# A change to a kernel

A Trainium2 kernel in raw Bass. Each change is traced through the code before it is run; then its result is given, and at the end why.

## The inputs

From the reference program:

~~~python
kernel_name = 'mk_pixart_seq_d4_seqx_r4_77e580'
~~~

The reference program's inputs, by name, type and shape:

~~~text
x: float32 [4, 1024, 256]
cond_1024: float32 [4, 256]
ctx_1024: float32 [4, 77, 256]
mask_BxS2_ik0: int32 [4, 77]
L0_xcond_ln_gamma: float32 [256]
L0_xcond_ln_beta: float32 [256]
L0_xcond_Wq: float32 [256, 256]
L0_xcond_Wk: float32 [256, 256]
L0_xcond_Wv: float32 [256, 256]
L0_xcond_router_W: float32 [768, 3]
L0_xcond_router_b: float32 [3]
L0_xcond_e_w1: float32 [3, 768, 512]
L0_xcond_e_b1: float32 [3, 512]
L0_xcond_e_w2: float32 [3, 512, 256]
L0_xcond_e_b2: float32 [3, 256]
L0_xcond_gate_w1: float32 [768, 256]
L0_xcond_gate_b1: float32 [256]
L0_xcond_gate_w2: float32 [256, 256]
L0_xcond_gate_b2: float32 [256]
L0_xcond_out_w: float32 [256, 256]
L0_xcond_out_b: float32 [256]
L1_xcond_ln1_g: float32 [256]
L1_xcond_ln1_b: float32 [256]
L1_xcond_ln3_g: float32 [256]
L1_xcond_ln3_b: float32 [256]
L1_xcond_ln2_g: float32 [256]
L1_xcond_ln2_b: float32 [256]
L1_xcond_sa_wq: float32 [256, 256]
L1_xcond_sa_bq: float32 [256]
L1_xcond_sa_wk: float32 [256, 256]
L1_xcond_sa_bk: float32 [256]
L1_xcond_sa_wv: float32 [256, 256]
L1_xcond_sa_bv: float32 [256]
L1_xcond_sa_wo: float32 [256, 256]
L1_xcond_sa_bo: float32 [256]
L1_xcond_ca_wq: float32 [256, 256]
L1_xcond_ca_bq: float32 [256]
L1_xcond_ca_wk: float32 [256, 256]
L1_xcond_ca_bk: float32 [256]
L1_xcond_ca_wv: float32 [256, 256]
L1_xcond_ca_bv: float32 [256]
L1_xcond_ca_wo: float32 [256, 256]
L1_xcond_ca_bo: float32 [256]
L1_xcond_tp_w: float32 [256, 768]
L1_xcond_tp_b: float32 [768]
L1_xcond_w1: float32 [256, 1024]
L1_xcond_b1: float32 [1024]
L1_xcond_w2: float32 [1024, 256]
L1_xcond_b2: float32 [256]
L2_xcond_adaln_w: float32 [256, 1536]
L2_xcond_adaln_b: float32 [1536]
L2_xcond_qkv_w: float32 [256, 768]
L2_xcond_qkv_b: float32 [768]
L2_xcond_sa_proj_w: float32 [256, 256]
L2_xcond_sa_proj_b: float32 [256]
L2_xcond_q_w: float32 [256, 256]
L2_xcond_q_b: float32 [256]
L2_xcond_kv_w: float32 [256, 512]
L2_xcond_kv_b: float32 [512]
L2_xcond_ca_proj_w: float32 [256, 256]
L2_xcond_ca_proj_b: float32 [256]
L2_xcond_fc1_w: float32 [256, 1024]
L2_xcond_fc1_b: float32 [1024]
L2_xcond_fc2_w: float32 [1024, 256]
L2_xcond_fc2_b: float32 [256]
L3_xcond_Wq: float32 [256, 256]
L3_xcond_bq: float32 [256]
L3_xcond_Wkv: float32 [256, 512]
L3_xcond_bkv: float32 [512]
L3_xcond_Wp: float32 [256, 256]
L3_xcond_bp: float32 [256]
L3_xcond_Wss_q: float32 [256, 512]
L3_xcond_bss_q: float32 [512]
L3_xcond_Wss_kv: float32 [256, 512]
L3_xcond_bss_kv: float32 [512]
~~~

## The kernel

This version passes the check below. Parts that the changes do not touch are left out, as marked.

~~~python
from contextlib import ExitStack
import concourse.bass as bass
from concourse import mybir
F32 = mybir.dt.float32
F32R = mybir.dt.float32r
I32 = mybir.dt.int32
ACT = mybir.ActivationFunctionType
ALU = mybir.AluOpType
AX = mybir.AxisListType
P = 128
B, N, D, S = 4, 1024, 256, 77
KC = D // P
NT = N // P
HALF = 512
NH = N // HALF
TPH = HALF // P
HEADS, HD = 16, 16
GH = 4
GROUPS = HEADS // GH
SP_ = S + 1
E, RH = 3, 512
SW = SP_ + E
RM = E * RH // P
GM = D // P
# ... lines 25 to 33 stand in the diff
SCALE = HD ** -0.5
COLS = [("L0_ln_gamma", 2), ("L0_ln_beta", 2), ("L0_e_b1", RM), ("L0_gate_b1", GM),
        ("L1_ln1_g", 2), ("L1_ln1_b", 2), ("L1_ln3_g", 2), ("L1_ln3_b", 2), ("L1_ln2_g", 2), ("L1_ln2_b", 2),
# ... lines 37 to 39 left out
COL, NCOL = {}, 0
# ... lines 41 to 47 left out
class Marks:
    def __init__(self, known=None):
        self.known, self.count, self.at, self.bank = known, {}, {}, {}
        self.start, self.now = {}, None
    def add(self, sem, step=None, by=1):
        self.count[sem.name] = self.count.get(sem.name, 0) + by
        if step is not None:
            assert (sem.name, self.now, step) not in self.at, step
            self.at[sem.name, self.now, step] = self.count[sem.name]
        return by
# ... lines 58 to 64 left out
    def upto(self, loop, it, sem, steps):
        if self.known is None:
            return it + 1
        k = self.known
        if not steps:
            return k.start[loop, it, sem.name]
        return max(k.at[sem.name, (loop, it) if (sem.name, (loop, it), step) in k.at else None, step] for step in steps)
    def put(self, step, bank):
        self.bank[self.now, step] = bank
    def where(self, step):
        return 0 if self.known is None else self.known.bank[self.now, step]
MODULES = [("L1sa", "self"), ("L1ca", "cross"), ("L1mlp", "mlp"), ("L2sa", "self"), ("L2ca", "cross"), ("L2mlp", "mlp"),
           ("L3ca", "cross")]
KIND = dict(MODULES)
def pass_schedule():
# ... lines 80 to 84 left out
    def self_lead(tag):
        first = tag == "L1sa"
        put(tag, ("T", 0), *[("load",)] * first, ("P", "q", 0, 0), ("P", "k", 0, 0), ("N", 1), ("T", 1),
# ... lines 88 to 93 stand in the diff
                    maxima += [("A", g, n, t, j) for i in range(2) for t in range(TPH) for j in (i, 2 + i)]
                    maxima += [("both", g, n, TPH - 1)]
                    last = [("M", g, n)]
                    continue
# ... lines 98 to 112 stand in the diff
            while taken < len(maxima) and (maxima[taken][0] != "A" or sum(m[0] == "A" for m in maxima[:taken]) < upto):
                put(tag, maxima[taken])
# ... lines 115 to 121 left out
        end = len(units)
# ... lines 123 to 158 left out
    def cross_lead(tag, before):
        first, then = projections("q", 0)
# ... lines 161 to 185 left out
        last = maxima[24:] + [("M", 0, 1)]
# ... lines 187 to 210 left out
    def mlp(tag, follow):
# ... lines 212 to 219 left out
    for i, (tag, kind) in enumerate(MODULES):
        follow = MODULES[i + 1][0] if i + 1 < len(MODULES) else None
        before = MODULES[i - 1][0] if i and MODULES[i - 1][1] == "self" else None
# ... lines 223 to 231 left out
PASS = pass_schedule()
# ... lines 233 to 237 left out
def stacked(e, lo, hi):
    return slice(STACK * e + lo, STACK * e + hi)
# ... lines 240 to 242 left out
def stacks_for(tag, engine, g, n, j):
    cross = KIND[tag] == "cross"
    pairs, halves = ((2 * g, 2 * g + 1), (0,)) if cross else ((2 * g + j // 2,), (j % 2,))
    return [(tag,) + stack for k in PASS if k[:2] == (tag, "K") for _, pair, stack, by in stack_pairs(*k[2:])
            if by == engine and pair in pairs and (k[5] in halves if k[3] == "k" else k[5] == n)]
def constant_rows(row):
    import numpy as np
# ... lines 250 to 261 stand in the diff
                    for row in places[part]:
                        for d in range(HD):
                            out[(2 * pp + e) * HD + d, SEL[which] + part * (PAIRS // KC) + pp, STACK * e + row + d] = 1.0
    return out
def build(nc, T, M):
    ctx = ExitStack()
    with ctx:
        at = [16512]
        def place(name, shape, dt=F32, offset=None):
            size = 4
            for d in shape[1:]:
                size *= d
            size = -(-size // 32) * 32
            if offset is None:
                offset = at[0]
                at[0] += size
            return nc.alloc_sbuf_tensor_at(name, shape, dt, offset=offset)
        def sem(name):
            return ctx.enter_context(nc.semaphore(name))
# ... lines 281 to 286 stand in the diff
        W2h = place("W2h", [P, FM, D], F32R, offset=behind + 4 * KC * FF)
        hTl = place("hTl", [P, KC, N], F32R, offset=behind + 4 * KC * FF + 4 * FM * D)
        assert behind + 4 * KC * FF + 4 * FM * D + 4 * KC * N <= at[0]
        hidh = place("hidh", [P, NH, FM, HALF], F32R, offset=r1)
        r1_end, at[0] = at[0], r1
# ... lines 292 to 302 left out
        at[0] = r1_end
        r2 = at[0]
        probs = place("probs", [P, 4, GH, HALF])
        r2_end, at[0] = at[0], r2
        qh = place("qh", [P, KC, N], F32R)
        ql = place("ql", [P, KC, N], F32R)
# ... lines 309 to 314 stand in the diff
        at[0] = r2
        hidh0 = place("hidh0", [P, 2, 4, HALF], F32R)
        hidl0 = place("hidl0", [P, 2, 4, HALF], F32R)
        assert at[0] <= r2_end
        at[0] = r2
# ... lines 320 to 325 left out
        at[0] = r2_end
# ... lines 327 to 336 left out
        whole = place("whole", [P, 4, HALF], offset=at[0] - 4 * NT * D)
# ... lines 338 to 344 left out
        wT = place("wT", [P, N], offset=at[0] - 4 * N)
        sg = place("sg", [P, 2, 2, D])
        mrow = place("mrow", [P, N], offset=at[0] - 4 * N)
# ... lines 348 to 353 stand in the diff
        sskv = place("sskv", [P, KC, 2 * D], offset=at[0] - 4 * (RM * P + D + E + 5))
        W2ol = place("W2ol", [P, RM, D], F32R)
        kv0T = place("kv0T", [P, 2 * KC, SP_])
# ... lines 357 to 361 left out
        at[0] = after_slots
        xin = place("xin", [P, NT, D])
        ident = place("ident", [P, P])
        sel = place("sel", [P, NSEL + 1, P], F32R)
        cols = place("cols", [P, NCOL])
# ... lines 367 to 387 left out
        row = [rows_now[:, i * D:(i + 1) * D] for i in range(6)]
        grow, rrow = row[0], row[1]
        st = small[:, 0:6 * NT].rearrange("p (t k) -> p t k", k=6)
        mv = small[:, 48:48 + 2 * NT].rearrange("p (t k) -> p t k", k=2)
        ve, rstd, nhalf = small[:, 64:72], small[:, 72:80], small[:, 80:88]
        zero = small[:, 88:89]
        nmx, es, rc4 = small[:, 102:110], small[:, 110:118], small[:, 118:126]
        lg = place("lg", [P, NT, E])
        qs_rows, ks_rows = (cols[:, COL[n]:COL[n] + 1] for n in ("qs_rows", "ks_rows"))
        rc = place("rc", [P, TPH * GH])
        rmx, rs, rrs = place("rmx", [P, NT]), place("rs", [P, NT]), place("rrs", [P, NT])
        mods = place("mods", [P, 16])
# ... lines 400 to 404 left out
        ps = ctx.enter_context(nc.psum_tensor("ps", [P, 8, HALF], F32))
# ... lines 406 to 409 left out
        W1 = slot[2][:].rearrange("p (c n) -> p c n", c=KC)
        W2 = slot[3][:].rearrange("p (c n) -> p c n", c=FM)
        mm_done, act_done, dve_done, pool_done = sem("mm_done"), sem("act_done"), sem("dve_done"), sem("pool_done")
        constants_loaded = sem("constants_loaded")
        experts_loaded = {name: sem(f"experts_{name}_loaded") for name in ("kv", "q", "fold", "tokens", "in", "out")}
        xin_loaded, residual_loaded, conditions_loaded = sem("xin_loaded"), sem("residual_loaded"), sem("conditions_loaded")
        slot_loaded = [sem(f"slot{i}_loaded") for i in range(4)]
# ... lines 417 to 422 stand in the diff
        block = ctx.enter_context(nc.Block())
        def col(name, c):
            return cols[:, COL[name] + c:COL[name] + c + 1]
        ATT = {
# ... lines 427 to 437 left out
        SLOT_OF.update(L1mlp=slot_loaded[2], L2mlp=slot_loaded[2])
# ... lines 439 to 448 left out
        ROWS_AT = {"sa_bo": 0, "ca_bo": 1, "b2": 2, "g_sa": 3, "sa_proj_b": 4, "g_ff": 5, "fc2_b": 6}
        OUTPUT_OF = {"sa_bo": (("L1_sa_bv", 0), 0), "sa_proj_b": (("L2_qkv_b", 4), 1)}
        LOADED = 16
# ... lines 452 to 457 stand in the diff
        def whole_of(name):
            same_half = [k for k in PASS if k[:2] == name[:2] and k[4] == name[4]]
            i = same_half.index(name)
            return 2 * name[4] + i % 2, same_half[i - 2] if i >= 2 else None
# ... lines 462 to 464 left out
        def _(sp):
            sp.dma_start(ident[:], T["ident"]).then_inc(constants_loaded, LOADED)
            sp.dma_start(router[:], wide(T["router_W"])).then_inc(constants_loaded, LOADED)
            sp.dma_start(cols[:], T["cols"]).then_inc(constants_loaded, LOADED)
            sp.dma_start(rows[:], T["rows"]).then_inc(constants_loaded, LOADED)
            sp.dma_start(eb2T[:], wide(T["e_b2T"])).then_inc(constants_loaded, LOADED)
            sp.dma_start(sel_in[:], T["sel"]).then_inc(constants_loaded, LOADED)
# ... lines 472 to 492 left out
            sp.wait_ge(mm_done, M.upto("blocks", 0, mm_done, ()))
            sp.wait_ge(pool_done, M.upto("blocks", 0, pool_done, ()))
            for k, n in enumerate(("wq", "wk", "wv", "wo")):
                sp.dma_start(w256(0, k), wide(T[f"L1_sa_{n}"])).then_inc(slot_loaded[0], M.add(slot_loaded[0], ("L1sa", k), LOADED))
            for it in M.passes("blocks"):
                def upto(sem, *steps):
                    return M.upto("blocks", it, sem, steps)
# ... lines 500 to 502 left out
                sp.wait_ge(pool_done, upto(pool_done))
                sp.dma_start(rows_now[:, 0:5 * D], T["rows_of"][it][:, 0:5 * D].to_broadcast([P, 5 * D])
                             ).then_inc(rows_loaded, M.add(rows_loaded, None, LOADED))
                r = ROW["ca_proj_b"]
                sp.dma_start(row[5][:], T["rows"][r:r + 1, :].to_broadcast([P, D])).then_inc(rows_loaded, M.add(rows_loaded, "first", LOADED))
# ... lines 508 to 515 stand in the diff
                        sp.wait_ge(act_done, upto(act_done, (tag,) + step))
                        for e in range(2):
                            sp.dma_start(qs[stacked(e, MAXROW, MAXROW + 1), 0:w // 2, n * HALF:(n + 1) * HALF].bitcast(F32),
                                         mrow[e:w:2, z * HALF:(z + 1) * HALF]
                                         ).then_inc(maxima_stacked[0][n], M.add(maxima_stacked[0][n], (tag, e), LOADED))
                def send_maxima(tag, g, n, t):
                    z, landed = maxima_of(tag, g, n)[0], maxima_stacked[g][n]
                    sp.wait_ge(dve_done, upto(dve_done, (tag, "both", g, n, t)))
                    at_column = n * HALF + t * P
                    for j in range(GH):
# ... lines 526 to 533 stand in the diff
                        elif kind == "M":
                            z, landed = maxima_of(tag, g, n)[0], maxima_stacked[g][n]
                            sp.wait_ge(act_done, upto(act_done, (tag, "M", g, n)))
                            for j in range(GH):
                                sp.dma_start(qs[stacked(j % 2, MAXROW, MAXROW + 1), 2 * g + j // 2, half].bitcast(F32),
                                             mrow[TPH * j:TPH * (j + 1), z * HALF:z * HALF + P]
                                             ).then_inc(landed, M.add(landed, (tag, j - GH + 2), LOADED))
                        elif kind == "O" and g < GROUPS - 1:
                            sp.wait_ge(act_done, upto(act_done, (tag, "O", g, n)))
# ... lines 543 to 547 left out
                            if (g, n) == (0, 0):
                                sp.wait_ge(pool_done, upto(pool_done, *[k for k in PASS if k[:2] == (tag, "P")]))
# ... lines 550 to 556 left out
                        elif kind == "W":
                            sp.wait_ge(weights_stored[n], upto(weights_stored[n], (tag, g)))
                            if g == 2:
                                sp.wait_ge(pool_done, upto(pool_done, (tag, "Q", 1, n)))
# ... lines 561 to 565 left out
                sp.wait_ge(pool_done, upto(pool_done, ("row", "L1sa")))
                sp.dma_start(xin[:], T["x0"][it + 1].rearrange("(t p) d -> p t d", p=P)).then_inc(x_loaded, M.add(x_loaded, None, LOADED))
                sp.wait_ge(mm_done, upto(mm_done, ("L1sa", "o", 3)))
                sp.dma_start(w256(0, 0, 768), wide(T["L2_qkv_w"])).then_inc(slot_loaded[0], M.add(slot_loaded[0], ("L2sa", 0), LOADED))
                sp.dma_start(w256(0, 3), wide(T["L2_sa_proj_w"])).then_inc(slot_loaded[0], M.add(slot_loaded[0], ("L2sa", 3), LOADED))
                stack_maxima("L1ca")
                sp.wait_ge(mm_done, upto(mm_done, ("L1ca", "o", 3)))
# ... lines 573 to 582 stand in the diff
                             ).then_inc(rows_loaded, M.add(rows_loaded, None, LOADED))
                sp.dma_start(row[2][:], T["rows"][r:r + 1, :].to_broadcast([P, D])).then_inc(rows_loaded, M.add(rows_loaded, "second", LOADED))
                send_outputs("L2sa")
                sp.wait_ge(mm_done, upto(mm_done, ("L2sa", "o", 3)))
                for k, n in enumerate(("wq", "wk", "wv", "wo")):
                    sp.dma_start(w256(0, k), wide(T[f"L1_sa_{n}"])).then_inc(slot_loaded[0], M.add(slot_loaded[0], None, LOADED))
                stack_maxima("L2ca")
                sp.wait_ge(mm_done, upto(mm_done, ("L2mlp", "up", NH - 1, FM - 1)))
                sp.dma_start(w256(2, 0), wide(T["L3_Wq"])).then_inc(slot_loaded[2], M.add(slot_loaded[2], ("L3ca", 0), LOADED))
                sp.dma_start(w256(2, 1, 512), wide(T["L3_Wkv"])).then_inc(slot_loaded[2], M.add(slot_loaded[2], ("L3ca", 1), LOADED))
                sp.dma_start(w256(2, 3), wide(T["L3_Wp"])).then_inc(slot_loaded[2], M.add(slot_loaded[2], ("L3ca", 3), LOADED))
                stack_maxima("L3ca")
        @block.tensor
        def _(pe):
            owner = {}
            ring = [0]
            def mm(out, lhsT, rhs, start=True, stop=True):
                return pe.matmul(out, lhsT, rhs, start=start, stop=stop)
# ... lines 601 to 697 left out
                def upto(sem, *steps):
                    return M.upto("experts", it, sem, steps)
# ... lines 700 to 804 left out
            for it in M.passes("blocks"):
# ... lines 806 to 809 left out
                def upto(sem, *steps):
                    return M.upto("blocks", it, sem, steps)
                weights_used, entered, scored = set(), set(), set()
                for name in PASS:
# ... lines 814 to 816 left out
                    if tag in ATT:
                        _, wq, wk, wv, wo, *_ = ATT[tag]
                        src = {"L3ca": kvT}.get(tag, ctxT if cross else hT)
# ... lines 820 to 851 left out
                        rings["single"] += 1
                        return (2 + rings["single"] % 4,)
# ... lines 854 to 860 stand in the diff
                        for c in range(KC):
                            b, banks = small()
                            _, act_was, dve_was = take((ln, "T", n, c), act=(ln, "hT", n, c), banks=banks)
# ... lines 864 to 870 left out
                    if kind == "cT":
                        b, banks = small()
                        _, act_was, dve_was = take(name, act="kvT", banks=banks)
# ... lines 874 to 877 left out
                    elif kind == "P":
                        which, c, n = step[1:]
                        w, rows_in, kn = (wq, hT, HALF) if which == "q" else (wk, src, SP_ if cross else HALF)
# ... lines 881 to 886 left out
                    elif kind == "V":
# ... lines 888 to 891 left out
                        for i in range(1 if cross else 2):
                            t = 2 * t2 + i
                            for k in range(KC):
# ... lines 895 to 901 stand in the diff
                        stacks = stack_pairs(who, which, c, n)
                        pe.wait_ge(pool_done, upto(pool_done, (tag, "P", which, c, n)))
# ... lines 904 to 906 left out
                        for pp, pair, stack, by in stacks:
                            b, act_was, dve_was = take((tag,) + stack, banks=single(), **{by: (tag,) + stack})
                            banks.append(b)
# ... lines 910 to 921 stand in the diff
                        g, n, t, j = step[1:]
                        a, banks = small()
                        _, act_was, dve_was = take(name, dve=name, banks=banks)
                        pe.wait_ge(act_done, upto(act_done, *stacks_for(tag, "act", g, n, j), *act_was))
                        pe.wait_ge(dve_done, upto(dve_done, *stacks_for(tag, "dve", g, n, j), *dve_was))
                        tt = slice((TPH * n + t) * P, (TPH * n + t + 1) * P)
                        if cross:
                            for pair in (2 * g, 2 * g + 1):
# ... lines 930 to 938 stand in the diff
                        z, w, _, _ = maxima_of(tag, g, n)
                        a, banks = small()
                        _, act_was, dve_was = take(name, act=name, banks=banks)
                        pe.wait_ge(act_done, upto(act_done, *act_was))
                        last = (tag, "A", GROUPS - 1, n, TPH - 1, 0) if cross else (tag, "both", g, n, TPH - 1)
                        pe.wait_ge(dve_done, upto(dve_done, last, *dve_was))
# ... lines 945 to 949 left out
                    elif kind == "S":
# ... lines 951 to 953 left out
                        if cross:
                            b = 2 + 2 * (rings["wide"] % 2)
                            rings["wide"] += 1
                            _, act_was, dve_was = take(name, act=name, banks=(b, b + 1))
# ... lines 958 to 962 left out
                        half = slice(n * HALF, (n + 1) * HALF)
                        if cross:
                            for e in range(2):
# ... lines 966 to 972 stand in the diff
                        full = (tag, "PV", g, n, kt)
                        u = buffer_of(full)
# ... lines 975 to 980 left out
                        elif kt == 0 and (kind == "PVh" or not halved):
                            out = (tag, "O", g, n)
                            _, act_was, dve_was = take(full, banks=(7,), **{"dve" if by_dve(*out) else "act": out})
                            pe.wait_ge(dve_done, upto(dve_done, *dve_was))
                        pe.wait_ge(act_done, upto(act_done, (tag, "S", g, n, kt, GH - (2 if cross else 1)), (tag, "V", 0 if cross else kt // 2), *act_was))
# ... lines 986 to 990 left out
                    elif kind == "OT":
                        g, n = step[1:]
                        a, banks = small()
                        _, act_was, dve_was = take(name, dve=(tag, "tok", g, n), banks=banks)
# ... lines 995 to 1000 left out
                    elif kind == "aT":
                        n, c = step[1:]
                        a, banks = small()
                        _, act_was, dve_was = take(name, banks=banks, **{"dve" if by_dve(*name) else "act": name})
# ... lines 1005 to 1020 left out
                    elif kind == "o":
                        t2 = step[1]
                        a, banks = small()
                        _, act_was, dve_was = take(name, dve=(tag, "x", t2), banks=banks)
# ... lines 1025 to 1047 left out
        def _(act):
# ... lines 1049 to 1112 left out
                def upto(sem, *steps):
                    return M.upto("experts", it, sem, steps)
# ... lines 1115 to 1171 left out
            GELU = {"L1mlp": (ACT.Gelu, "L1_b1"), "L2mlp": (ACT.Gelu_apprx_tanh, "L2_fc1_b")}
            for it in M.passes("blocks"):
                def upto(sem, *steps):
                    return M.upto("blocks", it, sem, steps)
                for name in PASS:
# ... lines 1177 to 1179 left out
                    if tag in ATT:
                        bq, bk, bv = ATT[tag][5:]
                    if kind == "load":
                        load_conditions(it, "blocks")
                        act.dma_start(mi[:], T["mask"][it]).then_inc(conditions_loaded, M.add(conditions_loaded, None, LOADED))
# ... lines 1185 to 1193 left out
                    elif kind == "cT":
# ... lines 1195 to 1197 left out
                        for c in range(KC):
                            act.activation(kvT[:, c, 0:S], ps[:, b, c * S:(c + 1) * S], ACT.Identity, bias=mod3[:, 6 + c:7 + c],
                                           scale=mod3[:, 4 + c:5 + c]).then_inc(act_done, M.add(act_done, ("kvT", c)))
                            act.activation(kvT[:, c, S:SP_], ps[:, b, (c + 1) * S - 1:(c + 1) * S], ACT.Identity, bias=mod3[:, 6 + c:7 + c],
# ... lines 1202 to 1211 stand in the diff
                                       bias=col(bias[0], bias[1] + c)).then_inc(act_done, M.add(act_done, name))
                    elif kind == "V":
                        t2, i = step[1], 1 if cross else 2
                        src = ps[0:kw, M.where(name), 0:i * D].rearrange("p (i h d) -> p i h d", i=i, d=HD)
                        act.wait_ge(mm_done, upto(mm_done, name))
                        act.activation(v[0:kw, 2 * t2:2 * t2 + i, :, 0:2 * HD:2], src, ACT.Copy).then_inc(act_done, M.add(act_done, name))
                    elif kind == "K":
                        which, n = step[2], step[4]
                        for _, pair, stack, by in stack_pairs(*step[1:]):
# ... lines 1221 to 1226 left out
                            elif cross:
                                if tag != "L3ca":
                                    act.wait_ge(dve_done, upto(dve_done, (tag, "zero")))
# ... lines 1230 to 1235 left out
                    elif kind == "M":
                        g, n = step[1:]
                        z, w, _, _ = maxima_of(tag, g, n)
                        act.wait_ge(mm_done, upto(mm_done, name))
                        k, m = (w, HALF) if cross else (TPH * GH, P)
                        act.activation(mrow[0:k, z * HALF:z * HALF + m], ps[0:k, M.where(name), 0:m], ACT.Copy
                                       ).then_inc(act_done, M.add(act_done, name))
# ... lines 1243 to 1248 stand in the diff
                        else:
                            src, dst = ps[:, M.where(name), :], probs[:, u % 4, j, :]
# ... lines 1251 to 1257 left out
                    elif kind == "O" and not cross and not by_dve(*name):
                        g, n = step[1:]
                        act.wait_ge(mm_done, upto(mm_done, (tag, "PV", g, n, NT - 1)))
                        if g:
                            act.wait_ge(outputs_moved[n], upto(outputs_moved[n], (tag, g - 1)))
                            act.wait_ge(sums_moved[n], upto(sums_moved[n], (tag, g - 1, GH - 1)))
# ... lines 1264 to 1272 left out
                    elif kind == "up":
                        n, m = step[1:]
                        func, bias = GELU[tag]
# ... lines 1276 to 1288 left out
        def _(dve):
            def stats(upto, tag, t, src):
                dve.bn_stats(st[:, t, :], src[:, t, :]).then_inc(dve_done, M.add(dve_done, (tag, "st", t)))
# ... lines 1292 to 1299 left out
            def normalise(upto, tag, h, src):
                dve.wait_ge(pool_done, upto(pool_done, (tag, "rstd", h)))
                for t in range(TPH * h, TPH * h + TPH):
                    dve.tensor_scalar(tok[:, t, :], src[:, t, :], mv[:, t, 0:1], rstd[:, t:t + 1], ALU.subtract, ALU.mult
                                      ).then_inc(dve_done, M.add(dve_done, (tag, "xh", t)))
            dve.memset(nhalf, -0.5)
            dve.memset(zero, 0.0)
            dve.wait_ge(constants_loaded, 6 * LOADED)
            dve.tensor_copy(a0[:, :, SP_:], router[:, 0:KC, :])
            dve.tensor_copy(sel[:], sel_in[:]).then_inc(dve_done, M.add(dve_done))
            dve.wait_ge(dve_done, 1)
            def before(sem, *steps):
# ... lines 1312 to 1317 left out
            for i in range(RM // 2):
                dve.wait_ge(act_done, before(act_done, ("W2oh", i)))
                part = slice(2 * i, 2 * i + 2)
                dve.tensor_tensor(W2ol[:, part, :], ps[:, M.where(("W2o", i)), :].rearrange("p (i d) -> p i d", i=2), W2oh[:, part, :].bitcast(F32),
                                  ALU.subtract).then_inc(dve_done, M.add(dve_done, ("W2ol", i)))
# ... lines 1323 to 1334 left out
            for i, parts in enumerate(MODULATED):
                dve.wait_ge(mm_done, before(mm_done, ("modulated", i)))
                b = M.where(("modulated", i))
                for j, (w, n, names) in enumerate(parts):
                    src, at_row = ps[0:B, b, j * D:(j + 1) * D], ROWS_AT[names[-1]]
# ... lines 1340 to 1359 left out
                def upto(sem, *steps):
                    return M.upto("experts", it, sem, steps)
# ... lines 1362 to 1465 left out
                def upto(sem, *steps):
                    return M.upto("blocks", it, sem, steps)
# ... lines 1468 to 1590 left out
        def _(pool):
# ... lines 1592 to 1609 left out
                def upto(sem, *steps):
                    return M.upto("experts", it, sem, steps)
# ... lines 1612 to 1622 left out
            for it in M.passes("blocks"):
                def upto(sem, *steps):
                    return M.upto("blocks", it, sem, steps)
                for name in PASS:
# ... lines 1627 to 1643 left out
                        pool.tensor_tensor(x[:], xin[:] if tag == "L1sa" else x[:], row[ROW_OF[tag]][:].unsqueeze(1).to_broadcast([P, NT, D]), ALU.add
                                           ).then_inc(pool_done, M.add(pool_done, ("row", tag)))
                    elif kind == "Q":
# ... lines 1647 to 1650 left out
                        both = hT[r, g // 2, n * HALF:(n + 1) * HALF]
                        pool.tensor_tensor(both, both, weights(n, r), ALU.mult).then_inc(pool_done, M.add(pool_done, name))
                    elif kind == "T" and KIND[tag] == "mlp":
                        split_tokens(upto, ln, hTl, step[1])
                    elif kind == "up":
                        n, m = step[1:]
                        pool.wait_ge(act_done, upto(act_done, name))
                        pool.tensor_tensor(hidl[:, n, m, :], hid[:, n, m, :], hidh[:, n, m, :].bitcast(F32), ALU.subtract
                                           ).then_inc(pool_done, M.add(pool_done, name))
                    elif kind == "split":
                        w, hi, lo, loaded = (W1, W1h, W1l, slot_loaded[2]) if step[1] == "W1" else (W2, W2h, W2l, slot_loaded[3])
                        pool.wait_ge(loaded, upto(loaded, tag))
                        if step[1] == "W1":
                            before = MODULES[[m for m, _ in MODULES].index(tag) - 2][0]
                            pool.wait_ge(mm_done, upto(mm_done, (before, "S", GROUPS - 1, NH - 1, NT - 1, GH - 1)))
                        pool.tensor_tensor(hi[:], w, zero.unsqueeze(2).to_broadcast(w.shape), ALU.add).then_inc(pool_done, M.add(pool_done, name + ("hi",)))
                        pool.wait_ge(pool_done, upto(pool_done, name + ("hi",)))
# ... lines 1668 to 1677 stand in the diff
    import numpy as np
    import concourse.bacc as bacc
    from concourse.bass_utils import run_bass_kernel_spmd
    def given(name):
        for full in (name, name.replace("_", "_xcond_", 1)):
            if full in inputs:
                return np.asarray(inputs[full])
        raise KeyError(name)
# ... lines 1686 to 1692 stand in the diff
    rows = np.stack([given("L0_out_b"), given("L0_gate_b2"), given("L1_sa_bo"), tp_b[0], tp_b[1], tp_b[2], given("L1_ca_bo"),
                     given("L1_b2"), given("L2_sa_proj_b"), ada[2], ada[5], given("L2_ca_proj_b"), given("L2_fc2_b"),
                     given("L3_bp"), router_b])
    ctx, cond, mask = given("ctx_1024"), given("cond_1024"), given("mask_BxS2_ik0")
    twice = np.concatenate([ctx, ctx[:, S - 1:S]], axis=1)
    arrays = {
# ... lines 1699 to 1703 left out
    for n in ("L0_Wk", "L0_Wv", "L0_e_w1", "L0_gate_w1", "L0_gate_w2", "L0_out_w", "L1_sa_wq", "L1_sa_wk", "L1_sa_wv",
              "L1_sa_wo", "L1_ca_wq", "L1_ca_wk", "L1_ca_wv", "L1_ca_wo", "L1_tp_w", "L1_w1", "L1_w2", "L2_adaln_w", "L2_qkv_w",
# ... lines 1706 to 1711 stand in the diff
        T = {n: nc.dram_tensor(f"in_{n}", a.shape, mybir.dt.from_np(a.dtype), kind="ExternalInput").ap() for n, a in arrays.items()}
        T["x0"] = nc.dram_tensor("x_after_block0", (B + 1, N, D), F32, kind="Internal").ap()
# ... lines 1714 to 1724 left out
~~~

## The check

Each version is built for the chip and then run in the instruction-level simulator with its race detector on. The run must end, and the outputs must be finite and agree with the reference within bounds. A version can fail by a data race, a semaphore race, a deadlock, NaN or inf, wrong values, a read of memory that it has not written, or a refusal by the build. The simulator fills memory that was never written with NaN and refuses most reads of bytes that still belong to an earlier tile. The race detector takes semaphore waits and drains, with what follows from them, as order. Queue order serves between TensorE's matmuls and transposes, except in the row-tile case below; on another engine it does not order a compute instruction's write after an earlier compute instruction's read, whatever the distance. It also counts as data races, when nothing orders them, two engines on one PSUM bank and 32-partition quadrant, reads included; two matmuls from different row tiles of one tiling mode into one bank and quadrant; and two Pool instructions in which different Q7 cores both read or both write the same 16 partitions, the cores being counted from each operand's start partition. A wait on an engine's compute instruction covers its earlier compute instructions. Most reads of SBUF or PSUM bytes last written under another tensor's name are refused, padding included.

## Change 1, to the kernel above

~~~diff
--- before.py
+++ after.py
@@ -25,9 +25,11 @@
 FF = 4 * D
 FM = FF // P
 STACK = 64
-MAXROW = 32
-MASKROW = 33
+MAXROW = 48
+MASKROW = 49
+PLACES = {"q": ((0, 16), (32,)), "k": ((0, 32), (16,))}
 PAIRS = HEADS // 2
+PROBS_KEPT = 2
 NSEL = 2 * 2 * (PAIRS // KC)
 SEL = {"q": 0, "k": NSEL // 2}
 MASKED = -1.0e30
@@ -88,6 +90,7 @@
             ("K", "dd--", "q", 0, 0), ("K", "aa--", "k", 0, 0), *[("mask",)] * first)
     def self_attention(tag, follow):
         maxima, last = [], []
+        moves = [("X", 2, which, e) for e in range(2) for which in "qk"]
         for g in range(GROUPS):
             for n in range(NH):
                 if (g, n) == (0, 0):
@@ -98,15 +101,15 @@
                 for t in range(TPH):
                     maxima += [("A", g, n, t, 0)] + last + [("A", g, n, t, j) for j in range(1, GH)]
                     last = [("both", g, n, t)]
+                    if g < 2:
+                        last += moves[:2]
+                        moves = moves[2:]
         maxima += last
-        def pair_of(which, c, n, first, who="a"):
-            return ("K", 2 * who + "--" if first else "--" + 2 * who, which, c, n)
-        beside = {2: [("P", "k", 0, 1)], 4: [("P", "q", 0, 1)], 6: [("V", 0), pair_of("k", 0, 1, True)],
-                  8: [pair_of("q", 0, 0, False)], 9: [pair_of("k", 0, 0, False)], 10: [("P", "q", 1, 0)], 11: [pair_of("k", 0, 1, False)],
-                  12: [("P", "k", 1, 0), pair_of("q", 0, 1, True)], 13: [pair_of("q", 0, 1, False)], 14: [("P", "q", 1, 1)],
-                  15: [pair_of("q", 1, 0, True, "A")], 16: [("P", "k", 1, 1)], 17: [pair_of("q", 1, 0, False, "A"), pair_of("k", 1, 0, True, "A")],
-                  18: [pair_of("k", 1, 0, False, "A"), pair_of("q", 1, 1, True, "A")],
-                  19: [pair_of("q", 1, 1, False, "A"), pair_of("k", 1, 1, True, "A")], 20: [pair_of("k", 1, 1, False, "A"), ("add",)]}
+        def pair_of(which, n):
+            return ("K", "aa--", which, 0, n)
+        beside = {2: [("P", "k", 0, 1)], 4: [("P", "q", 0, 1)], 6: [pair_of("k", 1)], 8: [pair_of("q", 1)],
+                  9: [("X", 1, which, e) for e in range(2) for which in "qk"] + [("V", 0)], 11: [("P", "q", 1, 0)], 13: [("P", "k", 1, 0)],
+                  15: [("P", "q", 1, 1)], 17: [("P", "k", 1, 1), ("add",)]}
         taken = 0
         def more(upto):
             nonlocal taken
@@ -250,12 +253,20 @@
     out = np.zeros((P, 1), np.float32)
     out[[row, STACK + row]] = 1.0
     return out
+def heads_apart(a, blocks):
+    import numpy as np
+    columns = np.arange(a.shape[-1])
+    for block in range(blocks):
+        for first, heads in ((P // 2, GH), (P, 2 * GH)):
+            at = block * D + first
+            columns[at:at + heads * HD] = at + np.arange(heads * HD).reshape(heads, HD).T.ravel()
+    return a[..., columns]
 def selections():
     import numpy as np
     out = np.zeros((P, NSEL + 1, P), np.float32)
     for pp in range(PAIRS // KC):
         out[2 * HD * pp, NSEL, [MASKROW, STACK + MASKROW]] = 1.0
-    for which, places in (("q", ((0, 16), (48,))), ("k", ((0, 48), (16,)))):
+    for which, places in PLACES.items():
         for part in range(2):
             for pp in range(PAIRS // KC):
                 for e in range(2):
@@ -281,6 +292,7 @@
         r1 = at[0]
         qs = place("qs", [P, PAIRS, N], F32R)
         ks = place("ks", [P, PAIRS, N], F32R)
+        moved_to = {"q": place("qs_moved", [P, PAIRS, N], offset=r1), "k": place("ks_moved", [P, PAIRS, N], offset=r1 + 4 * PAIRS * N)}
         kz = place("kz", [P, PAIRS, 2, SP_], F32R, offset=at[0] - 4 * PAIRS * N)
         behind = at[0] - 4 * PAIRS * N + 4 * PAIRS * 2 * SP_ + 4 * 32
         W1h = place("W1h", [P, KC, FF], F32R, offset=behind)
@@ -309,6 +321,8 @@
         kh = place("kh", [P, KC, N], F32R)
         kl = place("kl", [P, KC, N], F32R)
         assert at[0] <= r2_end
+        kept = {(which, 0): [place(f"{which}0{part}", [P, N], F32R, offset=r2 + 4 * (PROBS_KEPT * GH * HALF + (2 * i + k) * N))
+                             for k, part in enumerate("hl")] for i, which in enumerate("qk")}
         at[0] = r2
         hidl = place("hidl", [P, NH, FM, HALF], F32R, offset=r2)
         hid = place("hid", [P, NH, FM, HALF])
@@ -348,6 +362,8 @@
         W1l = place("W1l", [P, KC, FF], F32R, offset=at[0] + 2 * 4 * 2048)
         W2l = place("W2l", [P, FM, D], F32R, offset=at[0] + 3 * 4 * 2048)
         hTl0 = place("hTl0", [P, KC, N], F32R, offset=at[0])
+        kept.update({(which, 1): [place(f"{which}1{part}", [P, N], F32R, offset=at[0] + 4 * (2 * 2048 + (2 * i + k) * N))
+                                  for k, part in enumerate("hl")] for i, which in enumerate("qk")})
         slot = [place(f"slot{i}", [P, 2048]) for i in range(4)]
         after_slots, at[0] = at[0], at[0] - 3 * 4 * 2048
         u0 = place("u0", [P, RM * P + D + E])
@@ -417,6 +433,7 @@
         modulation_loaded, conditions4_loaded, modulation_stored = sem("modulation_loaded"), sem("conditions4_loaded"), sem("modulation_stored")
         mods_loaded, rows_loaded, x_loaded = sem("mods_loaded"), sem("rows_loaded"), sem("x_loaded")
         maxima_stacked = [[sem(f"maxima_{g}_{n}_stacked") for n in range(NH)] for g in range(GROUPS)]
+        group_moved, heads_moved = sem("group_moved"), sem("heads_moved")
         outputs_moved, sums_moved = ([sem(f"{what}_{n}_moved") for n in range(NH)] for what in ("outputs", "sums"))
         weights_stored, weights_spread = ([sem(f"weights_{n}_{what}") for n in range(NH)] for what in ("stored", "spread"))
         x_stored, out_stored = sem("x_stored"), [sem(f"out{t2}_stored") for t2 in range(4)]
@@ -452,6 +469,14 @@
         def wide(src):
             return src.rearrange("(c p) n -> p c n", p=P)
         UNITS = {tag: [k for k in PASS if k[:2] == (tag, "PV")] for tag in ATT}
+        def parts_of(tag, which, c):
+            hi, lo = (qh, ql) if which == "q" else (kh, kl)
+            return kept[which, c] if KIND[tag] == "self" else (hi[:, c], lo[:, c])
+        def heads_of(tag, which, part, e):
+            c, first = (0, P // 2) if part == 1 else (1, 0)
+            dst, pairs = moved_to[which], slice(PAIRS // KC // 2, PAIRS // KC) if part == 1 else slice(PAIRS // KC, PAIRS)
+            return [(dst[stacked(e, row, row + HD), pairs, :], tile[first + e:P:2, :].bitcast(F32))
+                    for tile, rows_at in zip(parts_of(tag, which, c), PLACES[which]) for row in rows_at]
         def buffer_of(name):
             tag, _, g, n, kt = name[:5]
             return UNITS[tag].index((tag, "PV", g, n, kt)) % 4
@@ -508,8 +533,6 @@
                 sp.dma_start(mods[:], T["mods_of"][it]).then_inc(mods_loaded, M.add(mods_loaded, "mods", LOADED))
                 for k, n in enumerate(("wq", "wk", "wv", "wo")):
                     sp.dma_start(w256(1, k), wide(T[f"L1_ca_{n}"])).then_inc(slot_loaded[1], M.add(slot_loaded[1], ("L1ca", k), LOADED))
-                sp.dma_start(W1, wide(T["L1_w1"])).then_inc(slot_loaded[2], M.add(slot_loaded[2], "L1mlp", LOADED))
-                sp.dma_start(W2, wide(T["L1_w2"])).then_inc(slot_loaded[3], M.add(slot_loaded[3], "L1mlp", LOADED))
                 def stack_maxima(tag):
                     for n in range(NH):
                         z, w, _, step = maxima_of(tag, 0, n)
@@ -526,8 +549,27 @@
                         sp.dma_start(qs[stacked(j % 2, MAXROW, MAXROW + 1), 2 * g + j // 2, at_column:at_column + P].bitcast(F32),
                                      mx[:, z, 0, TPH * j + t:TPH * j + t + 1]
                                      ).then_inc(landed, M.add(landed, (tag, j - GH + 2) if t == TPH - 1 else None, LOADED))
+                def send_heads(tag, part, which, e):
+                    moved, c = group_moved if part == 1 else heads_moved, part - 1
+                    end = (tag, part) if (which, e) == ("k", 1) else None
+                    for n in range(NH):
+                        sp.wait_ge(pool_done, upto(pool_done, (tag, "P", which, c, n)))
+                    if which == "k":
+                        pairs = slice(PAIRS // KC // 2, PAIRS // KC) if part == 1 else slice(PAIRS // KC, PAIRS)
+                        sp.dma_start(moved_to["k"][stacked(e, MAXROW, MAXROW + 1), pairs, :], T["ones"][:, 0:(pairs.stop - pairs.start) * N]
+                                     ).then_inc(moved, M.add(moved, None, LOADED))
+                    for i, (dst, src) in enumerate(heads_of(tag, which, part, e)):
+                        sp.dma_start(dst, src).then_inc(moved, M.add(moved, end if i == 2 else None, LOADED))
+                    if part == 2 and end:
+                        sp.wait_ge(heads_moved, upto(heads_moved, end))
+                        for dst, s, name in (W1, 2, {"L1sa": "L1_w1", "L2sa": "L2_fc1_w"}[tag]), (W2, 3, {"L1sa": "L1_w2", "L2sa": "L2_fc2_w"}[tag]):
+                            then = tag[:2] + "mlp"
+                            sp.dma_start(dst, wide(T[name])).then_inc(slot_loaded[s], M.add(slot_loaded[s], then, LOADED))
                 def send_outputs(tag):
-                    for _, kind, g, n, *rest in [k for k in PASS if k[0] == tag and k[1] in ("both", "M", "O", "R", "W")]:
+                    for _, kind, g, n, *rest in [k for k in PASS if k[0] == tag and k[1] in ("both", "M", "O", "R", "W", "X")]:
+                        if kind == "X":
+                            send_heads(tag, g, n, *rest)
+                            continue
                         half, rows_of = slice(n * HALF, (n + 1) * HALF), slice(g % 2 * (P // 2), (g % 2 + 1) * (P // 2))
                         if kind == "both" and (g, n) != (0, 0):
                             send_maxima(tag, g, n, rest[0])
@@ -573,10 +615,6 @@
                 sp.dma_start(w256(1, 0), wide(T["L2_q_w"])).then_inc(slot_loaded[1], M.add(slot_loaded[1], ("L2ca", 0), LOADED))
                 sp.dma_start(w256(1, 1, 512), wide(T["L2_kv_w"])).then_inc(slot_loaded[1], M.add(slot_loaded[1], ("L2ca", 1), LOADED))
                 sp.dma_start(w256(1, 3), wide(T["L2_ca_proj_w"])).then_inc(slot_loaded[1], M.add(slot_loaded[1], ("L2ca", 3), LOADED))
-                sp.wait_ge(mm_done, upto(mm_done, ("L1mlp", "up", NH - 1, FM - 1)))
-                sp.dma_start(W1, wide(T["L2_fc1_w"])).then_inc(slot_loaded[2], M.add(slot_loaded[2], "L2mlp", LOADED))
-                sp.wait_ge(mm_done, upto(mm_done, ("L1mlp", "o", 3)))
-                sp.dma_start(W2, wide(T["L2_fc2_w"])).then_inc(slot_loaded[3], M.add(slot_loaded[3], "L2mlp", LOADED))
                 sp.wait_ge(pool_done, upto(pool_done, ("row", "L1mlp")))
                 r = ROW["bp"]
                 sp.dma_start(rows_now[:, 0:2 * D], T["rows_of"][it][:, 5 * D:7 * D].to_broadcast([P, 2 * D])
@@ -854,7 +892,7 @@
                     if kind in ("P", "V") and tag not in weights_used:
                         weights_used.add(tag)
                         pe.wait_ge(SLOT_OF[tag], upto(SLOT_OF[tag], LAST_LOAD[tag]))
-                    if kind in ("begin", "load", "mask", "N", "add", "O", "R", "W", "Q", "both", "zero", "context", "out", "split"):
+                    if kind in ("begin", "load", "mask", "N", "add", "O", "R", "W", "Q", "both", "zero", "context", "out", "split", "X"):
                         continue
                     if kind == "T":
                         n = step[1]
@@ -895,7 +933,7 @@
                                 ins = mm(ps[0:kw, b, i * D:(i + 1) * D], src[:, k, t * P:t * P + kw], wv[:, k, :], k == 0, k == KC - 1)
                     elif kind == "K":
                         who, which, c, n = step[1:]
-                        hi, lo = (qh, ql) if which == "q" else (kh, kl)
+                        hi, lo = parts_of(tag, which, c)
                         kn = SP_ if cross and which == "k" else HALF
                         part = slice(n * HALF, n * HALF + kn)
                         masked = tag == "L1ca" and which == "k"
@@ -910,12 +948,12 @@
                             pe.wait_ge(act_done, upto(act_done, *act_was))
                             pe.wait_ge(dve_done, upto(dve_done, *dve_was))
                             r = slice(0, P) if who.isupper() else slice(2 * HD * pp, 2 * HD * (pp + 1))
-                            mm(ps[:, b, 0:kn], sel[r, SEL[which] + pp, :], hi[r, c, part], True, False)
+                            mm(ps[:, b, 0:kn], sel[r, SEL[which] + pp, :], hi[r, part], True, False)
                         for (pp, pair, stack, by), b in zip(stacks, banks):
                             r = slice(0, P) if who.isupper() else slice(2 * HD * pp, 2 * HD * (pp + 1))
                             if masked:
                                 mm(ps[:, b, 0:kn], sel[r, NSEL, :], mrowb[r], False, False)
-                            mm(ps[:, b, 0:kn], sel[r, SEL[which] + PAIRS // KC + pp, :], lo[r, c, part], False, True
+                            mm(ps[:, b, 0:kn], sel[r, SEL[which] + PAIRS // KC + pp, :], lo[r, part], False, True
                                ).then_inc(mm_done, M.add(mm_done, (tag,) + stack))
                         continue
                     elif kind == "A":
@@ -930,9 +968,13 @@
                                 o = pair % 2 * 2 * SP_
                                 ins = mm(ps[:, a, o:o + 2 * SP_], qs[:, pair, tt], kz[:, pair])
                         else:
+                            if g == 1:
+                                pe.wait_ge(group_moved, upto(group_moved, (tag, 1)))
+                            elif g > 1:
+                                pe.wait_ge(heads_moved, upto(heads_moved, (tag, 2)))
                             pair, i = 2 * g + j // 2, j % 2
                             for e in range(2):
-                                r = stacked(e, 0, STACK)
+                                r = stacked(e, 0, MAXROW)
                                 ins = mm(ps[:, a + e, :], qs[r, pair, tt], ks[r, pair, i * HALF:(i + 1) * HALF])
                     elif kind == "M":
                         g, n = step[1:]
@@ -966,7 +1008,7 @@
                                 r = stacked(e, 0, STACK) if n * GROUPS + g >= 2 else slice(0, P)
                                 ins = mm(ps[0:kw, b + e, :], kz[r, h // 2, e, 0:kw], qs[r, h // 2, half])
                         else:
-                            r = stacked(h % 2, 0, STACK)
+                            r = stacked(h % 2, 0, MAXROW + 1)
                             ins = mm(ps[:, b, :], ks[r, h // 2, kt * P:(kt + 1) * P], qs[r, h // 2, half])
                     elif kind in ("PV", "PVh"):
                         g, n, kt = step[1:]
@@ -1202,10 +1244,10 @@
                                            scale=mod3[:, 4 + c:5 + c]).then_inc(act_done, M.add(act_done, "kvT" if c == KC - 1 else ("kvT2", c)))
                     elif kind == "P":
                         which, c, n = step[1:]
-                        hi, bias, kn = (qh, bq, HALF) if which == "q" else (kh, bk, SP_ if cross else HALF)
+                        hi, (bias, kn) = parts_of(tag, which, c)[0], (bq, HALF) if which == "q" else (bk, SP_ if cross else HALF)
                         w, used = whole_of(name)
                         act.wait_ge(mm_done, upto(mm_done, name))
-                        act.activation(hi[:, c, n * HALF:n * HALF + kn], ps[:, M.where(name), 0:kn], ACT.Identity, bias=col(bias[0], bias[1] + c))
+                        act.activation(hi[:, n * HALF:n * HALF + kn], ps[:, M.where(name), 0:kn], ACT.Identity, bias=col(bias[0], bias[1] + c))
                         if used:
                             act.wait_ge(pool_done, upto(pool_done, used))
                         act.activation(whole[:, w, 0:kn], ps[:, M.where(name), 0:kn], ACT.Identity,
@@ -1243,6 +1285,8 @@
                     elif kind == "S":
                         g, n, kt, j = step[1:]
                         u = UNITS[tag].index((tag, "PV", g, n, kt))
+                        if not cross and (u, j) == (PROBS_KEPT, 0):
+                            act.wait_ge(group_moved, upto(group_moved, (tag, 1)))
                         act.wait_ge(mm_done, upto(mm_done, name, *UNITS[tag][max(u - 4, 0):max(u - 3, 0)]))
                         if cross:
                             src, dst = ps[0:kw, M.where(name):M.where(name) + 2, :], probs[0:kw, u % 4, j:j + 2, :]
@@ -1668,10 +1712,10 @@
                         pool.tensor_tensor(lo[:], w, hi[:].bitcast(F32), ALU.subtract).then_inc(pool_done, M.add(pool_done, name))
                     elif kind == "P":
                         which, c, n = step[1:]
-                        hi, lo, kn = (qh, ql, HALF) if which == "q" else (kh, kl, SP_ if cross else HALF)
+                        (hi, lo), kn = parts_of(tag, which, c), SP_ if cross and which == "k" else HALF
                         part = slice(n * HALF, n * HALF + kn)
                         pool.wait_ge(act_done, upto(act_done, name))
-                        pool.tensor_tensor(lo[:, c, part], whole[:, whole_of(name)[0], 0:kn], hi[:, c, part].bitcast(F32), ALU.subtract
+                        pool.tensor_tensor(lo[:, part], whole[:, whole_of(name)[0], 0:kn], hi[:, part].bitcast(F32), ALU.subtract
                                            ).then_inc(pool_done, M.add(pool_done, name))
 _OUT = (B, N, D)
 def kernel(**inputs):
@@ -1686,7 +1730,8 @@
     def again(a):
         return np.concatenate([a, a[B - 1:B]])
     fixed = {"qs_rows": constant_rows(MASKROW), "ks_rows": constant_rows(MAXROW)}
-    cols = np.concatenate([fixed[n].T if n in fixed else given(n).reshape(-1, P) for n, _ in COLS]).T
+    apart = {"L1_sa_bq": 1, "L1_sa_bk": 1, "L2_qkv_b": 2}
+    cols = np.concatenate([fixed[n].T if n in fixed else heads_apart(given(n), apart.get(n, 0)).reshape(-1, P) for n, _ in COLS]).T
     tp_b, ada = given("L1_tp_b").reshape(3, D), given("L2_adaln_b").reshape(6, D)
     router_b = np.zeros((D,), np.float32)
     router_b[0:E] = given("L0_router_b")
@@ -1706,6 +1751,9 @@
               "L2_sa_proj_w", "L2_q_w", "L2_kv_w", "L2_ca_proj_w", "L2_fc1_w", "L2_fc2_w", "L3_Wq", "L3_Wkv", "L3_Wp",
               "L3_Wss_q", "L3_Wss_kv"):
         arrays[n] = given(n)
+    for n, which in (("L1_sa_wq", 1), ("L1_sa_wk", 1), ("L2_qkv_w", 2)):
+        arrays[n] = heads_apart(arrays[n], which)
+    arrays["ones"] = np.ones((1, PAIRS // KC * N), np.float32)
     arrays = {n: np.ascontiguousarray(a) for n, a in arrays.items()}
     def program(marks):
         nc = bacc.Bacc("TRN2", target_bir_lowering=False, num_devices=1)
~~~

### Trace

1. Hunks in order.
   - Constants: `MAXROW` 32→48, `MASKROW` 33→49; new `PLACES`, `PROBS_KEPT = 2`.
   - Schedule: new "X" steps; the `K` steps for pairs 2 to 7 of self attention are gone; `beside` is renumbered.
   - Host: `heads_apart` permutes q/k weight and bias columns; `selections` uses `PLACES`.
   - Memory: `moved_to` (`qs_moved`, `ks_moved`) sits over `qs`, `ks`; `kept` tiles sit over half of `probs` and over slots 2 and 3.
   - Semaphores: `group_moved`, `heads_moved`.
   - Helpers: `parts_of`, `heads_of`.
   - SP: the early `W1`/`W2` loads and the L2 loads with their waits are removed; `send_heads` is added and loads the weights at its end.
   - PE: skips "X", uses `parts_of` in K, contracts over 48 or 49 rows, waits for the moves.
   - ACT: `parts_of` in P, a wait at unit 2. Pool: `parts_of` in P.
   - Host: `apart`, the `ones` array.

2. Do the stacked rows still give the right product? q holds high parts at 0–15 and 16–31 and low at 32–47. k holds high at 0–15 and 32–47 and low at 16–31. The row products are qh·kh, qh·kl and ql·kh, 48 rows. `A` reads `stacked(e, 0, MAXROW)`, rows 0–47 or 64–111. `S` reads 49 rows, so row 48 adds q's maximum times k's one. Row 49, the mask row, lies outside both, and the self path needs no mask. The arithmetic stands.

3. Does the DMA deliver heads in the right order? Part 1 takes `tile[64 + e:128:2]`, 32 rows by 1024, into `[16, 2, 1024]`: 32768 elements each. `heads_apart` places dim d of head h at 64 + 4d + h. Stepping by 2 from e gives 2d + pair, the destination's partition-then-pair order. Part 2 takes 64 rows into `[16, 4, 1024]` with 8d + h, giving 4d + pair: pairs 4 to 7. Bias columns take the same permutation through `apart`, with two blocks for `L2_qkv_b`; V is the third block and stays. K still serves heads 0 to 3, whose columns are not permuted. Values agree.

4. Do the `kept` tiles fit and survive? For c = 0 they start at float 2·4·512 = 4096 of `probs` and take 4·1024, ending at 8192, the size of `probs` (4·4·512). These are probs buffers 2 and 3. ACT's first write there is unit 2, preceded by `act.wait_ge(group_moved, upto(group_moved, (tag, 1)))`. For c = 1 they span 2·2048 to 4·2048, exactly slots 2 and 3.
   The refill of slots 2 and 3 follows `sp.wait_ge(heads_moved, upto(heads_moved, end))`, so the DMA reads are finished first.

5. Removed waits: `("L1mlp", "up", ...)` and `("L1mlp", "o", 3)` guarded `W1`, `W2`. In L2sa the DMA now follows `heads_moved`, which follows Pool's P, ACT's P and PE's P of L2sa. PE issues those after L1mlp's matmuls, and a completion wait covers earlier ones. The old readers on PE are therefore behind. Other readers' lines are partly left out.

6. Semaphore counts: per part, four (which, e) calls move 3 DMAs each, plus `ones` twice: 14·16 = 224. The recorded end falls on the third DMA of ("k", 1), and `moves` runs q, k for e = 0, then q, k for e = 1, so ("k", 1) is last. Waits are for the full total, which matches the Trainium skill's DMA page: only the full count says that all data landed.

7. Could ACT at unit 2 wait for a move that needs a later ACT step? X part 1 needs `("P", "k", 0, 1)` and `("P", "q", 0, 1)`, at keys 2 and 4; X comes at 9. The meaning of the keys lies in lines left out. `pair_of("k", 1)` at 6 precedes its first use if keys count A steps: the first eight A of (0, 0) use i = 0 and the next eight use i = 1. Under that reading X comes before any S. No cycle is shown by the printed lines.

8. Are the moves ordered after the last readers of `qs` and `ks`? `send_heads` waits on Pool's P for both n, hence on PE having passed the previous module's S. PE readers are closed by that chain.

9. Who writes the bytes that A reads for group 1, and under which name? Before the change, K evacuated every pair into `qs` and `ks`. Now `beside` has only `("K", "aa--", which, 0, n)`, pairs 0 and 1. Pairs 2 and 3 come from `heads_of`, with `dst = moved_to[which]`, and `moved_to` is `place("qs_moved", [P, PAIRS, N], offset=r1)`: a separate tensor at the address of `qs`. `place` calls `nc.alloc_sbuf_tensor_at(name, ...)`, so the name differs. The reader is `mm(ps[:, a + e, :], qs[r, pair, tt], ks[r, pair, ...])`, under `qs` and `ks`.

10. Is there a later write under `qs` that covers them? `send_maxima` writes `qs[stacked(j % 2, MAXROW, MAXROW + 1), ...]`, row 48 only. Rows 0–47 of pair 2 stay last written under `qs_moved`, and those of `ks` under `ks_moved`; k's row 48 too, from `ones`. The check refuses most reads of bytes last written under another tensor's name. The existing maxima DMAs avoid this by writing through `qs[...].bitcast(F32)`, which keeps the name.

11. First trip: step `("A", 1, 0, 0, 0)` of L1sa has pair = 2, e = 0, rows 0–47. It waits for `group_moved` and so certainly comes after the alias writes. The ordering is sound; the name is not. Groups 2 and 3 on `heads_moved` repeat it for pairs 4 to 7.

12. Weighing: arithmetic, space and semaphore totals close; deadlock depends on hidden keys and is not shown. The read in step 11 occurs on every schedule, in the first pass of the blocks. The forecast is a refusal of the read of `qs`/`ks` pair 2 as bytes belonging to another tensor. What remains uncertain is how strictly that rule treats an exact alias.

Verdict before the run: it reads memory that it has not written, or goes out of bounds (chance of passing: 30 in 100).

### Result

The version read memory that it had not written, or went out of bounds.

~~~text
RuntimeError: Attempt to read data for sbuf tensor qs_49 (id: 6) accessed memory that's potentially conflicting with
  - qs_moved_51 (line 289, 
~~~

## Trying a fix

Step 9 found it: the message's qs_49 is the name PE reads, and qs_moved_51, created at its line 289, is the `moved_to` alias. The text is cut after that line number. `ks_moved`, including the `ones` row, needs the same cure: DMA writes through `qs` and `ks`.

~~~diff
--- before.py
+++ after.py
@@ -293,5 +293,5 @@
         qs = place("qs", [P, PAIRS, N], F32R)
         ks = place("ks", [P, PAIRS, N], F32R)
-        moved_to = {"q": place("qs_moved", [P, PAIRS, N], offset=r1), "k": place("ks_moved", [P, PAIRS, N], offset=r1 + 4 * PAIRS * N)}
+        moved_to = {"q": qs, "k": ks}
         kz = place("kz", [P, PAIRS, 2, SP_], F32R, offset=at[0] - 4 * PAIRS * N)
         behind = at[0] - 4 * PAIRS * N + 4 * PAIRS * 2 * SP_ + 4 * 32
@@ -476,5 +476,5 @@
             c, first = (0, P // 2) if part == 1 else (1, 0)
             dst, pairs = moved_to[which], slice(PAIRS // KC // 2, PAIRS // KC) if part == 1 else slice(PAIRS // KC, PAIRS)
-            return [(dst[stacked(e, row, row + HD), pairs, :], tile[first + e:P:2, :].bitcast(F32))
+            return [(dst[stacked(e, row, row + HD), pairs, :].bitcast(F32), tile[first + e:P:2, :].bitcast(F32))
                     for tile, rows_at in zip(parts_of(tag, which, c), PLACES[which]) for row in rows_at]
         def buffer_of(name):
@@ -557,5 +557,5 @@
                     if which == "k":
                         pairs = slice(PAIRS // KC // 2, PAIRS // KC) if part == 1 else slice(PAIRS // KC, PAIRS)
-                        sp.dma_start(moved_to["k"][stacked(e, MAXROW, MAXROW + 1), pairs, :], T["ones"][:, 0:(pairs.stop - pairs.start) * N]
+                        sp.dma_start(moved_to["k"][stacked(e, MAXROW, MAXROW + 1), pairs, :].bitcast(F32), T["ones"][:, 0:(pairs.stop - pairs.start) * N]
                                      ).then_inc(moved, M.add(moved, None, LOADED))
                     for i, (dst, src) in enumerate(heads_of(tag, which, part, e)):
~~~

The moves and the `ones` rows now land under the names that `A` and `S` read. The bytes, shapes, F32 view, semaphore totals and waits stay as they were, and the existing maxima DMAs already write `qs` through the same kind of view. No space is added. The first refusal may have hidden a race or a wrong value later in the pass, since several guards of the shared regions rest on left-out lines. Chance of passing: 77 in 100.

The patched version was refused by the build.

~~~text
DOES NOT COMPILE: [INTERNAL_ERROR] [NCC_INLA001] Unhandled exception with message: === BIR verification failed ===
Reason: Instruction output is consumed by FP32r matmult I-5951 but is not rounded to FP32r
Instruction: I-214
Opcode: DMACopy
Instruction Source: (DMACopy: I-214)Source Kernel "program:"File "kernel.py",line 559
Output index: 0
Argument AP:
Access Pattern: [[8192,1],[1,2048]]
Offset: 395264
Memory Location: {ks_50}@SB<0,49280>(128x32768)#Internal DebugInfo: <ks_50||[128, 8, 1024]>
[cut]
~~~

### A second try, on top of the first

The name fault is the only one the first run reported; that patch stopped at the build, so its cure is not yet shown in the simulator. The first cause fits still, but its patch fell short: under its true name a DMA output now meets the FP32r rule. The message points at a DMACopy into `ks_50`, offset 395264 = 48·8192 + 2·1024, 2048 elements: row 48, pairs 2 and 3, e = 0. That is the `ones` transfer, whose source is DRAM and unrounded; the alias had hidden it. The kernel's maxima DMAs, from SBUF into `qs`, passed this build check before. A repair can supply ones from SBUF, rounded. ACT's K steps likely leave them in row 48 of `ks` pairs 0 and 1 through `ks_rows`, which `S` needs there anyway. Copying those rows needs a wait on the K steps. The array `ones` then goes.

~~~diff
--- before.py
+++ after.py
@@ -557,6 +557,9 @@
                     if which == "k":
                         pairs = slice(PAIRS // KC // 2, PAIRS // KC) if part == 1 else slice(PAIRS // KC, PAIRS)
-                        sp.dma_start(moved_to["k"][stacked(e, MAXROW, MAXROW + 1), pairs, :].bitcast(F32), T["ones"][:, 0:(pairs.stop - pairs.start) * N]
-                                     ).then_inc(moved, M.add(moved, None, LOADED))
+                        sp.wait_ge(act_done, upto(act_done, *[s for j in range(GH) for s in stacks_for(tag, "act", 0, 0, j)]))
+                        for first in range(pairs.start, pairs.stop, 2):
+                            sp.dma_start(ks[stacked(e, MAXROW, MAXROW + 1), first:first + 2, :].bitcast(F32),
+                                         ks[stacked(e, MAXROW, MAXROW + 1), 0:2, :].bitcast(F32)
+                                         ).then_inc(moved, M.add(moved, None, LOADED))
                     for i, (dst, src) in enumerate(heads_of(tag, which, part, e)):
                         sp.dma_start(dst, src).then_inc(moved, M.add(moved, end if i == 2 else None, LOADED))
@@ -1754,5 +1757,4 @@
     for n, which in (("L1_sa_wq", 1), ("L1_sa_wk", 1), ("L2_qkv_w", 2)):
         arrays[n] = heads_apart(arrays[n], which)
-    arrays["ones"] = np.ones((1, PAIRS // KC * N), np.float32)
     arrays = {n: np.ascontiguousarray(a) for n, a in arrays.items()}
     def program(marks):
~~~

Row 48 of pairs 2 to 7 now comes from rows that ACT rounds, and the new wait names both halves of pairs 0 and 1. Part 2 gains two transfers, which `M.add` counts, and the recorded end stays on the last one. The K steps precede X at key 9, so no cycle is seen. The chief risk is that the build also refuses the head moves, which are DMA writes too; it named only the DRAM transfer. Races hidden so far remain possible. Chance of passing: 62 in 100.

The patched version passed the check.

The run confirms that the refusals are gone and no cycle or race follows; it was not run on a chip. Moves keep values and addresses, so the renaming only quiets the check; the ones change source, not value. That ACT leaves ones in row 48 of pairs 0 and 1 was guessed from left-out lines. Given up are the array `ones` and its independence from the K steps. Neither patch was proven alone. That the source of the ones had to be rounded is not shown: the maxima DMAs copy into `qs` from `mrow`, which is placed as F32, and the build accepted them before the change.

## Why change 1 failed

The check's rule on names decides the first fault: most reads of bytes last written under another tensor's name are refused, even where the two tensors cover the same addresses. Before the change, K steps put every pair into `qs` and `ks` under those names.

The second rule is the build's: where an FP32r matmul consumes the output of a plain DMA of an F32 input from DRAM, that output is refused as not rounded to FP32r. The alias had kept this DMA's output apart from the tensor that the matmul reads. Before the change, the K steps presumably wrote the rows of ones of `ks` by way of `ks_rows`, in lines that are left out; the selections pass from `sel_in` through `dve.tensor_copy` before PE reads `sel`. The last run shows that copies from SBUF through `.bitcast(F32)` are accepted.

By the code, a chip would not be harmed by the alias: its addresses are those of `qs` and `ks`, and `group_moved` and `heads_moved` order the moves before the reads. The failing version was not run on a chip.

The trace in hindsight. Steps 9 to 11 hold and decided the first fault. The result settles the doubt in step 12: an exact alias is refused as well.

The trace did not ask how the build would judge the row of ones under its true name, so the second fault appeared only after the renaming. Step 6's 224 per part holds for the failing version; in the patched version part 2 has two more transfers, 16·16 = 256.

Step 7 rested on a guessed meaning of the `beside` keys, and the "other readers" in step 5 and the chain in step 8 lean partly on left-out lines. The patched version keeps that schedule and those waits, adds one on the K steps, and its run showed no deadlock or race.

To carry over. When a change redirects DMA writes through a second tensor placed over an existing one, check under which name the later readers take those bytes. In this check, a same-address view such as `.bitcast(F32)` of the original keeps the name, while a new `place` does not. Then check what the build asks of each writer under that name: here a plain DMA of the F32 array `ones` from DRAM into an FP32r operand was refused.
